# A change to a kernel

A Trainium2 kernel in raw Bass. Each change is traced through the code before it is run; then its result is given, and at the end why.

## The inputs

From the reference program:

~~~python
kernel_name = 'mk_sandwich_d2_jaxref_r8_f2f84b'
~~~

The reference program's inputs, by name, type and shape:

~~~text
L0_attn_x: float32 [4, 512, 256]
L0_attn_W_qkv: float32 [256, 768]
L0_attn_b_qkv: float32 [768]
L0_attn_W_out: float32 [256, 256]
L0_attn_b_out: float32 [256]
L0_ffn_Wr: float32 [32, 256]
L0_ffn_br: float32 [32]
L0_ffn_W1: float32 [32, 128, 256]
L0_ffn_W2: float32 [32, 256, 128]
L0_ffn_Ws1: float32 [256, 256]
L0_ffn_Ws2: float32 [256, 256]
L1_attn_W_attn: float32 [256, 768]
L1_attn_W_proj: float32 [256, 256]
L1_attn_lambda_q1: float32 [256]
L1_attn_lambda_k1: float32 [256]
L1_attn_lambda_q2: float32 [256]
L1_attn_lambda_k2: float32 [256]
L1_ffn_ln_w: float32 [256]
L1_ffn_ff_ln_w: float32 [256]
L1_ffn_wq: float32 [256, 2048]
L1_ffn_wk: float32 [256, 512]
L1_ffn_wv: float32 [256, 512]
L1_ffn_wo: float32 [2048, 256]
L1_ffn_gate_w: float32 [256, 8]
L1_ffn_w1: float32 [8, 256, 896]
L1_ffn_w3: float32 [8, 256, 896]
L1_ffn_w2: float32 [8, 896, 256]
~~~

## The kernel

This version passes the check below. Parts that the changes do not touch are left out, as marked.

~~~python
from contextlib import ExitStack
import concourse.bass as bass
from concourse import mybir
F32 = mybir.dt.float32
F32R = mybir.dt.float32r
BF16 = mybir.dt.bfloat16
U32 = mybir.dt.uint32
I32 = mybir.dt.int32
ALU = mybir.AluOpType
ACT = mybir.ActivationFunctionType
AX = mybir.AxisListType
P = 128
B, S, D = 4, 512, 256
KT = D // P
NQ = S // P
NT = B * NQ
T = B * S
H = 16
QUADS = B * H // 4
HD = D // H
GD, KVH = 128, 4
# ... lines 22 to 30 left out
class Core:
    def __init__(self, nc, ctx):
        self.nc, self.ctx, self.sems = nc, ctx, []
# ... lines 34 to 38 left out
        self.bank = [ctx.enter_context(nc.psum_tensor(f"bank{i}", [P, 512], F32)) for i in range(8)]
    def sb(self, name, shape, dt):
        return self.ctx.enter_context(self.nc.sbuf_tensor(name, shape, dt))
    def sem(self, name):
        self.sems.append(self.nc.alloc_semaphore(name))
        return self.sems[-1]
# ... lines 45 to 52 left out
class Norm:
    def __init__(self, c, ctx, name):
        nc = c.nc
        def sb(n, shape):
            return ctx.enter_context(nc.sbuf_tensor(f"{name}_{n}", shape, F32))
# ... lines 58 to 89 left out
def tile_of(x, b, q):
    return x[:, bass.ds(b * NQ + q, 1), :].rearrange("p a d -> p (a d)")
# ... lines 92 to 96 left out
        block = nc.Block()
        with block:
            @block.sync
            def _(sp):
                sp.dma_start(c.ident[:, :], a["ident"]).then_inc(mask_in, 16)
                sp.dma_start(mask[:, :], a["causal"]).then_inc(mask_in, 16)
                sp.dma_start(before[:, :], a["before"]).then_inc(mask_in, 16)
                sp.dma_start(iota[:, :], a["iota"].partition_broadcast(P)).then_inc(mask_in, 16)
                sp.dma_start(c.x[:, :, :], a["x"].rearrange("b (q p) d -> p (b q) d", p=P)).then_inc(x_in, 16)
                sp.wait_ge(x_in, 16)
            @block.vector
            def _(v):
                v.wait_ge(mask_in, 64)
                nc.vector.tensor_copy(c.identb[:, :], c.ident[:, :]).then_inc(cast, 1)
                nc.vector.tensor_copy(c.causal[:, :], mask[:, :]).then_inc(cast, 1)
            @block.gpsimd
            def _(g):
                g.memset(c.mhalf[:, :], -0.5)
def narrow_projection(c, name, w_qk, w_v, b_qk, b_v, lambdas, q_parts, k_parts, vals):
    nc = c.nc
    with ExitStack() as ctx:
        def sb(n, shape, dt=F32):
            return ctx.enter_context(nc.sbuf_tensor(f"{name}_{n}", shape, dt))
        def sem(n):
            return c.sem(f"{name}_{n}")
# ... lines 122 to 130 left out
        w_in, mul_ready = sem("w_in"), sem("mul_ready")
# ... lines 132 to 142 left out
        block = nc.Block()
# ... lines 144 to 220 left out
            def _(g):
                with g.Fori(0, B) as b:
                    norm.root(g, b)
# ... lines 224 to 285 left out
def grouped_attention(c, name, q_src, k_src, vals, out):
# ... lines 287 to 289 left out
    PRODUCTS = [(0, 0), (0, 1), (1, 0)]
    with ExitStack() as ctx:
        def sb(n, shape, d=F32):
            return ctx.enter_context(nc.sbuf_tensor(f"{name}_{n}", shape, d))
        def sem(n):
            return c.sem(f"{name}_{n}")
# ... lines 296 to 298 left out
        pT = [[sb(f"pT{i}_{part}", [P, NQ, S], F32R) for part in ("high", "low")] for i in range(2)]
        vq = [[sb(f"v{i}_{part}", [P, NQ, GD], F32R) for part in ("high", "low")] for i in range(2)]
        nmax, rsum, rinv = sb("nmax", [P, 8, NQ]), sb("rsum", [P, 8, NQ]), sb("rinv", [P, 8, NQ])
        o_slot = [sb(f"o{i}", [P, S]) for i in range(2)]
        loaded = [sem("loaded0"), sem("loaded1")]
        o_free = [sem("o_free0"), sem("o_free1")]
        scores_done, max_ready, exp_done, scaled, turned, high_ready, low_ready, v_high, v_low, pv_done, o_ready, rinv_ready, last_scaled, spare = (
# ... lines 306 to 314 left out
        block = nc.Block()
# ... lines 316 to 439 left out
            def _(g):
                with g.Fori(0, STEPS // 8) as m:
                    for j in range(8):
                        for qt in range(NQ - 1):
                            g.wait_ge(rinv_ready, NQ * (8 * m + j) + qt + 1)
                            hold(g, spare)
                            tile = probs[j % 2][:, qt, 0:width[qt]]
                            g.tensor_scalar(tile, tile, rinv[:, j, qt:qt + 1], None, ALU.mult).then_inc(scaled, 1)
# ... lines 448 to 485 left out
def narrow_attention(c, name, q_parts, k_parts, vals, out, causal):
# ... lines 487 to 494 left out
    with ExitStack() as ctx:
        def sb(n, shape, d=F32):
            return ctx.enter_context(nc.sbuf_tensor(f"{name}_{n}", shape, d))
        def sem(n):
            return c.sem(f"{name}_{n}")
# ... lines 500 to 509 left out
        oT = sb("oT", [P, S])
        rinv = sb("rinv", [P, NQ, 4])
        loaded = [sem(f"loaded{s}") for s in range(4)]
# ... lines 513 to 520 left out
        block = nc.Block()
        with block:
            @block.sync
            def _(sp):
                def load_quad(quad, s):
                    for j in range(8):
                        for dst, src, part in ((qs[s], q_parts, Q_PART[j]), (ks[s], k_parts, K_PART[j])):
                            sp.dma_start(dst[16 * j:16 * (j + 1), :, :],
                                         src[part, bass.ds(quad, 1), :, :].rearrange("a (u d) s -> d (a u) s", d=HD)
                                         ).then_inc(loaded[s], 16)
                for s in range(4):
                    load_quad(s, s)
                with sp.Fori(1, B) as b:
                    for s in range(4):
                        sp.wait_ge(cols_done, b * (NQ * H) + (4 * NQ * (s + 1) - NQ * H))
                        load_quad(4 * b + s, s)
            @block.tensor
            def _(pe):
                def rows(b, h, qt):
                    s, u, w = h // 4, h % 4, keys(qt)
                    if u == 0 and qt == 0:
                        pe.wait_ge(loaded[s], (b + 1) * 256)
# ... lines 543 to 592 left out
                pe.sem_inc(max_ready, 2)
                pe.sem_inc(o_ready, 2)
                pe.sem_inc(max_turned, 1)
# ... lines 596 to 609 left out
            def _(a):
                def keep_maxima(b, g):
                    a.wait_ge(max_turned, 2 * b + g + 2)
                    nc.scalar.copy(mT[g][:, :], mbank[:, :]).then_inc(mT_ready, 1)
# ... lines 614 to 622 left out
                a.sem_inc(pv_done, 2)
# ... lines 624 to 630 left out
            def _(g):
# ... lines 632 to 635 left out
                def part(i):
                    return mparts[:, :, 8 * i:8 * i + 8].rearrange("p q j -> p j q")
                def split_maxima(n):
# ... lines 639 to 641 left out
                    g.tensor_copy(part(0), nmax[:, :, :]).then_inc(split, 1)
                    g.wait_ge(split, n * 4 + 1)
                    g.tensor_tensor(rest[:, :, :], nmax[:, :, :], part(0), ALU.subtract).then_inc(split, 1)
                    g.wait_ge(split, n * 4 + 2)
                    hold(g, spare)
                    g.tensor_copy(part(1), rest[:, :, :]).then_inc(split, 1)
                    g.wait_ge(split, n * 4 + 3)
                    g.tensor_tensor(part(2), rest[:, :, :], part(1), ALU.subtract).then_inc(split, 1)
                def hold_values(b, quad):
                    g.wait_ge(pv_done, H * b + (1 if quad < 2 else 4))
                    hold(g, spare)
                    g.tensor_copy(vq[quad][:, :, :, 0:HD], vals[:, bass.ds(H * b + 4 * quad, 4), :, :]).then_inc(held, 1)
# ... lines 654 to 659 left out
            def _(v):
# ... lines 661 to 666 left out
                def keep_quad(b, quad):
                    v.wait_ge(pv_done, H * b + 4 * quad + 6)
                    nc.vector.tensor_copy(oT[:, :], obank[quad % 2][:, :]).then_inc(oT_ready, 1)
# ... lines 670 to 690 left out
                nc.vector.tensor_reduce(pick_f[:, :], c.ident[:, 0:24].rearrange("p (t j) -> p j t", t=3), AX.X,
                                        ALU.add).then_inc(pick_ready, 1)
# ... lines 693 to 702 left out
def narrow_output(c, name, attended, w_out, bias, factor):
    nc = c.nc
    with ExitStack() as ctx:
        def sb(n, shape):
            return ctx.enter_context(nc.sbuf_tensor(f"{name}_{n}", shape, F32))
        def sem(n):
            return c.sem(f"{name}_{n}")
        norm = Norm(c, ctx, name)
        w, bias_row = sb("w", [P, KT, D]), sb("bias", [P, D])
        o, oT = sb("o", [P, NQ, D]), sb("oT", [P, KT, S])
        y, t = sb("y", [P, NQ, D]), sb("t", [P, NQ, D])
        w_in, o_ready, tr_done, oT_ready, y_done, y_ready, t_ready, x_ready, spare = (
            sem(n) for n in ("w_in", "o_ready", "tr_done", "oT_ready", "y_done", "y_ready", "t_ready", "x_ready", "spare"))
        tr, py = c.bank[0:2], c.bank[2:4]
        n_w = 1 + (bias is not None)
        block = nc.Block()
        with block:
            @block.sync
            def _(sp):
                sp.dma_start(w[:, :, :], weights(w_out)).then_inc(w_in, 16)
                if bias is not None:
                    sp.dma_start(bias_row[:, :], bias.partition_broadcast(P)).then_inc(w_in, 16)
            @block.gpsimd
            def _(g):
                def keep_o(b):
                    g.wait_ge(tr_done, b * KT + KT)
                    hold(g, spare)
                    g.tensor_copy(o[:, :, :], attended[:, bass.ds(b * NQ, NQ), :]).then_inc(o_ready, 1)
                keep_o(0)
                with g.Fori(0, B - 1) as b:
                    keep_o(b + 1)
                    norm.root(g, b)
                norm.root(g, B - 1)
            @block.tensor
            def _(pe):
# ... lines 738 to 743 left out
                def group(b, last):
                    pe.wait_ge(oT_ready, b * KT + KT)
                    pe.wait_ge(y_ready, b * 2 + 2)
                    for q in range(NQ):
# ... lines 748 to 750 left out
                        if q % 2:
                            mm.then_inc(y_done, 1)
                    if not last:
                        turn(b + 1)
                pe.sem_inc(tr_done, KT)
                pe.sem_inc(y_done, 2)
                pe.sem_inc(y_ready, 2)
                pe.wait_ge(w_in, 16 * n_w)
# ... lines 759 to 763 left out
            def _(a):
                with a.Fori(0, B) as b:
                    for k in range(KT):
                        a.wait_ge(tr_done, b * KT + k + 3)
                        if k == 0:
                            a.wait_ge(y_done, b * 2 + 2)
                        nc.scalar.activation(oT[:, k, :], tr[k][:, :], ACT.Copy, scale=factor).then_inc(oT_ready, 1)
            @block.vector
            def _(v):
                if bias is not None:
                    v.wait_ge(w_in, 16 * n_w)
                with v.Fori(0, B) as b:
                    for i in range(2):
                        v.wait_ge(y_done, b * 2 + i + 3)
# ... lines 778 to 789 left out
def add_normed(c, v, norm, b, tile, t, t_ready, x_ready):
    for q in range(NQ):
        norm.apply(q, t[:, q, :], tile(q)).then_inc(t_ready, 1)
    for q in range(NQ):
        v.wait_ge(t_ready, b * NQ + q + 1)
        c.nc.vector.tensor_tensor(tile_of(c.x, b, q), tile_of(c.x, b, q), t[:, q, :], ALU.add).then_inc(x_ready, 1)
def router_input(c, name, src, rms, col_scale, w_router, bias, n_experts, hT_all, h_all, logits,
                 h_slots=None):
    nc = c.nc
    with ExitStack() as ctx:
        def sb(n, shape):
            return ctx.enter_context(nc.sbuf_tensor(f"{name}_{n}", shape, F32))
        def sem(n):
            return c.sem(f"{name}_{n}")
# ... lines 804 to 808 left out
        w_in, h_ready, tr_done, hT_ready, kept, lg_done, lg_ready, spare = (
            sem(n) for n in ("w_in", "h_ready", "tr_done", "hT_ready", "kept", "lg_done", "lg_ready", "spare"))
# ... lines 811 to 815 left out
        block = nc.Block()
        with block:
            @block.sync
            def _(sp):
                sp.dma_start(w[:, :, :], weights(w_router)).then_inc(w_in, 16)
                if bias is not None:
                    sp.dma_start(row[:, :], bias.partition_broadcast(P)).then_inc(w_in, 16)
                if col_scale is not None:
                    sp.dma_start(col[:, :], col_scale).then_inc(w_in, 16)
                if h_slots is not None:
                    sp.wait_ge(zero_ready, 1)
                    tiles = BLOCKS * SLOTS // P
                    for i in range(0, tiles, 8):
                        n = min(8, tiles - i)
                        sp.dma_start(h_slots[i * P:(i + n) * P, :].rearrange("(i p) d -> p i d", p=P), zero[:, 0:n, :]).then_inc(zeroed, 16)
                    sp.wait_ge(zeroed, 16 * -(-tiles // 8))
            @block.vector
            def _(v):
                if h_slots is not None:
                    nc.vector.memset(zero[:, :, :], 0.0).then_inc(zero_ready, 1)
                v.wait_ge(w_in, 16 * n_w)
                def keep_h(b):
# ... lines 838 to 842 left out
                    for q in range(NQ):
                        norm.apply(q, h[:, q, :], tile_of(src, b, q), rms).then_inc(h_ready, 1)
                def keep_logits(b):
# ... lines 846 to 848 left out
                    if bias is not None:
                        nc.vector.tensor_tensor(dst, lg, row[:, :].unsqueeze(1).to_broadcast([P, NQ, n_experts]),
                                                ALU.add).then_inc(lg_ready, 1)
# ... lines 852 to 859 left out
            def _(g):
                g.sem_inc(kept, kept_per)
                def keep(b):
                    if h_all is not None:
                        g.wait_ge(h_ready, b * NQ + NQ)
                        hold(g, spare)
                        g.tensor_copy(h_all[:, bass.ds(b * NQ, NQ), :], h[:, :, :]).then_inc(kept, 1)
                    for k in range(KT if h_all is None else 0):
                        g.wait_ge(hT_ready, b * KT + k + 1)
                        hold(g, spare)
                        g.tensor_copy(hT_all[:, k, bass.ds(b * S, S)], hT[:, k, :]).then_inc(kept, 1)
                norm.root(g, 0, rms)
                with g.Fori(0, B - 1) as b:
                    norm.root(g, b + 1, rms)
                    keep(b)
                keep(B - 1)
            @block.scalar
            def _(a):
                with a.Fori(0, B) as b:
                    for k in range(KT):
                        a.wait_ge(tr_done, b * KT + k + 3)
                        if h_all is None:
                            a.wait_ge(kept, b * KT + k + 1)
                        if col_scale is None:
                            nc.scalar.copy(hT[:, k, :], tr[k][:, :]).then_inc(hT_ready, 1)
                        else:
                            nc.scalar.activation(hT[:, k, :], tr[k][:, :], ACT.Copy, scale=col[:, k:k + 1]).then_inc(hT_ready, 1)
            @block.tensor
            def _(pe):
                pe.sem_inc(tr_done, KT)
                pe.sem_inc(lg_ready, 1)
                pe.wait_ge(w_in, 16 * n_w)
# ... lines 892 to 913 left out
        self.v, self.sem, self.n = v, sem, 0
# ... lines 915 to 918 left out
def sigmoid_gates(c, name, logits, iota, gates):
    nc = c.nc
    KG, EG = 4, E0 // G0
    with ExitStack() as ctx:
        def sb(n, shape, dt=F32):
            return ctx.enter_context(nc.sbuf_tensor(f"{name}_{n}", shape, dt))
# ... lines 925 to 932 left out
        block = nc.Block()
        with block:
            @block.scalar
            def _(a):
                nc.scalar.activation(ex[:, :, :], logits[:, :, :], ACT.Exp, scale=-1.0).then_inc(ex_ready, 1)
# ... lines 938 to 978 left out
def relu2_experts(c, name, hT, gates, w, acc):
    nc = c.nc
    WC = KT * M0
    PAIRS = E0 // 2
    PRODUCTS = [(0, 0), (0, 1), (1, 0)]
    with ExitStack() as ctx:
        def sb(n, shape, dt=F32):
            return ctx.enter_context(nc.sbuf_tensor(f"{name}_{n}", shape, dt))
        def sem(n):
            return c.sem(f"{name}_{n}")
        ws = [sb(f"w{s}", [P, 2, WC + D]) for s in range(2)]
        wp = [[sb(f"w{s}_{part}", [P, 2, WC + D], F32R) for part in ("high", "low")] for s in range(2)]
        hp = [sb(f"h_{part}", [P, KT, T], F32R) for part in ("high", "low")]
        relu, act = sb("relu", [P, 4, S]), sb("act", [P, 4, S])
        ap = [sb(f"act_{part}", [P, 4, S], F32R) for part in ("high", "low")]
        loaded = [sem("loaded0"), sem("loaded1")]
        h_high, h_low, w_high, w_low, up_done, relu_ready, act_ready, act_high, act_low, y_done, acc_done, zeroed = (
            sem(n) for n in ("h_high", "h_low", "w_high", "w_low", "up", "relu", "act", "act_high", "act_low", "y", "acc", "zeroed"))
        ph, py = c.bank[0:4], c.bank[4:8]
        def ahead(p, u):
            return p + (u + 2) // 8, (u + 2) % 8
        block = nc.Block()
        with block:
            @block.sync
            def _(sp):
                def load(pair, s):
                    sp.dma_start(ws[s][:, :, :], w[bass.ds(pair, 1), :, :, :].rearrange("a p i n -> p (a i) n")).then_inc(loaded[s], 16)
                load(0, 0)
                load(1, 1)
                with sp.Fori(1, PAIRS // 2) as m:
                    for s in range(2):
                        sp.wait_ge(w_low, 2 * m + (s - 1))
                        load(2 * m + s, s)
                sp.wait_ge(w_low, PAIRS - 1)
                load(PAIRS, 0)
            @block.tensor
            def _(pe):
                def up(p, u, s):
                    g, i = u // 2, u % 2
                    if u == 0:
                        pe.wait_ge(w_low, p + 1)
# ... lines 1020 to 1026 left out
                def down(p, u, s):
# ... lines 1028 to 1030 left out
                    for q in range(NQ):
                        for n, (x, y) in enumerate(PRODUCTS):
                            mm = nc.tensor.matmul(py[2 * i + q // 2][:, (q % 2) * D:(q % 2 + 1) * D],
                                                  ap[x][:, u % 4, q * P:(q + 1) * P], wp[s][y][:, i, WC:], start=(n == 0), stop=(n == 2))
                    mm.then_inc(y_done, 1)
# ... lines 1036 to 1049 left out
            def _(a):
                def split_weights(p, s, count, first=False):
                    a.wait_ge(loaded[s], 16 * count)
                    if not first:
                        a.wait_ge(y_done, 8 * p - 7)
                    nc.scalar.copy(wp[s][0][:, :, :], ws[s][:, :, :]).then_inc(w_high, 1)
                def unit(p, u):
# ... lines 1057 to 1059 left out
                    nc.scalar.copy(ap[0][:, u % 4, :], act[:, u % 4, :]).then_inc(act_high, 1)
                split_weights(0, 0, 1, True)
                for g in range(B):
                    for k in range(KT):
                        nc.scalar.copy(hp[0][:, k, g * S:(g + 1) * S], hT[:, k, g * S:(g + 1) * S]).then_inc(h_high, 1)
# ... lines 1065 to 1073 left out
            def _(g):
                def low_weights(p, s):
                    g.wait_ge(w_high, p + 1)
                    g.tensor_tensor(wp[s][1][:, :, :], ws[s][:, :, :], wp[s][0][:, :, :], ALU.subtract).then_inc(w_low, 1)
                def unit(p, u):
                    g.wait_ge(act_high, 8 * p + u + 1)
                    g.tensor_tensor(ap[1][:, u % 4, :], act[:, u % 4, :], ap[0][:, u % 4, :], ALU.subtract).then_inc(act_low, 1)
                low_weights(0, 0)
                with g.Fori(0, PAIRS // 2) as m:
                    for s in range(2):
                        for u in range(8):
                            unit(2 * m + s, u)
                            if u == 4:
                                low_weights(2 * m + s + 1, 1 - s)
                for u in range(8):
                    unit(PAIRS, u)
            @block.vector
            def _(v):
# ... lines 1092 to 1095 left out
                def add(p, u, shared):
                    g, i = u // 2, u % 2
                    v.wait_ge(y_done, 8 * p + u + 1)
                    for q in range(NQ):
                        tile = acc[:, NQ * g + q, :]
                        y = py[2 * i + q // 2][:, (q % 2) * D:(q % 2 + 1) * D]
                        v.wait_ge(acc_done, NQ * (8 * p + u) + (NQ + q + 1))
                        if shared:
                            nc.vector.tensor_tensor(tile, y, tile, ALU.add).then_inc(acc_done, 1)
                        else:
                            gate = gates[:, NQ * g + q, bass.ds(2 * p + i, 1)]
                            nc.vector.scalar_tensor_tensor(out=tile, in0=y, scalar=gate, in1=tile,
                                                           op0=ALU.mult, op1=ALU.add).then_inc(acc_done, 1)
                v.sem_inc(acc_done, 2 * NQ)
                for g in range(B):
                    for k in range(KT):
                        v.wait_ge(h_high, 2 * g + k + 1)
                        nc.vector.tensor_tensor(hp[1][:, k, g * S:(g + 1) * S], hT[:, k, g * S:(g + 1) * S],
                                                hp[0][:, k, g * S:(g + 1) * S], ALU.subtract).then_inc(h_low, 1)
# ... lines 1115 to 1118 left out
                with v.Fori(0, PAIRS // 2) as m:
                    for s in range(2):
                        for u in range(8):
                            square(*ahead(2 * m + s, u))
                            add(2 * m + s, u, False)
                for u in range(8):
                    if u < 6:
                        square(PAIRS, u + 2)
                    add(PAIRS, u, True)
def add_normed_sum(c, name, acc, plus=None):
    nc = c.nc
    with ExitStack() as ctx:
        norm = Norm(c, ctx, name)
        y = ctx.enter_context(nc.sbuf_tensor(f"{name}_y", [P, NQ, D], F32))
        t = ctx.enter_context(nc.sbuf_tensor(f"{name}_t", [P, NQ, D], F32))
        y_ready, t_ready, x_ready = (c.sem(f"{name}_{n}") for n in ("y_ready", "t_ready", "x_ready"))
        block = nc.Block()
        with block:
            @block.vector
            def _(v):
                with v.Fori(0, B) as b:
                    if plus is not None:
                        nc.vector.tensor_tensor(y[:, :, :], acc[:, bass.ds(b * NQ, NQ), :], plus[:, bass.ds(b * NQ, NQ), :],
                                                ALU.add).then_inc(y_ready, 1)
                        v.wait_ge(y_ready, b + 1)
                    def tile(q):
                        return tile_of(acc, b, q) if plus is None else y[:, q, :]
                    norm.statistics(v, b, tile)
                    norm.wait(v, b)
                    add_normed(c, v, norm, b, tile, t, t_ready, x_ready)
            @block.gpsimd
            def _(g):
                with g.Fori(0, B) as b:
                    norm.root(g, b)
def grouped_projection(c, name, a, z, vals, q_dram, k_dram):
# ... lines 1154 to 1156 left out
    with ExitStack() as ctx:
        def sb(n, shape):
            return ctx.enter_context(nc.sbuf_tensor(f"{name}_{n}", shape, F32))
        def sem(n):
            return c.sem(f"{name}_{n}")
# ... lines 1162 to 1168 left out
        w_in, z_ready, h_ready, tr_done, hT_ready, v_done, v_kept, qk_done, swapped, terms, rot_ready, spare = (
            sem(n) for n in ("w_in", "z_ready", "h_ready", "tr_done", "hT_ready", "v_done", "v_kept", "qk_done",
                             "swapped", "terms", "rot_ready", "carry"))
        stored = [sem(f"stored{quad}") for quad in range(5)]
        tr, ps, pv = c.bank[0:2], c.bank[2:6], c.bank[6:8]
        block = nc.Block()
        with block:
            @block.sync
            def _(sp):
                for quad in range(5):
                    sp.sem_inc(stored[quad], 16)
                for dst, src in ((wqk[:, :, :], weights(a["d_wqk"])), (wv[:, :, :], weights(a["d_wv"])),
                                 (col[:, :], a["d_ln"]), (rope[:, :, :, :], a["d_rope"])):
                    sp.dma_start(dst, src).then_inc(w_in, 16)
                with sp.Fori(0, B) as b:
                    for quad in range(5):
                        sp.wait_ge(rot_ready, b * NC + (4 * quad + 4 + 2))
                        if quad < 4:
                            dst = q_dram[bass.ds(4 * b + quad, 1), :, :, :].rearrange("a p u s -> p (a u) s")
                        else:
                            dst = k_dram[bass.ds(4 * b, 4), :, :, :].rearrange("g p u s -> p (g u) s")
# ... lines 1190 to 1193 left out
            def _(v):
                def keep_z(b):
                    norm_x.wait(v, b)
                    for q in range(NQ):
                        norm_x.apply(q, tile_of(z, b, q), tile_of(c.x, b, q)).then_inc(z_ready, 1)
                    v.wait_ge(z_ready, b * NQ + NQ)
                    norm_z.statistics(v, b, lambda q: tile_of(z, b, q), rms=True)
                def keep_h(b):
                    norm_z.wait(v, b)
                    v.wait_ge(tr_done, b * KT + KT)
                    for q in range(NQ):
                        norm_z.apply(q, h[:, q, :], tile_of(z, b, q), rms=True).then_inc(h_ready, 1)
                def group(b, last):
                    if not last:
                        norm_x.statistics(v, b + 1, lambda q: tile_of(c.x, b + 1, q))
# ... lines 1209 to 1217 left out
                v.wait_ge(w_in, 64)
                norm_x.statistics(v, 0, lambda q: tile_of(c.x, 0, q))
# ... lines 1220 to 1225 left out
            def _(g):
                def group(b, last):
                    for cc in range(NC):
# ... lines 1229 to 1231 left out
                        g.tensor_tensor(rot[:, cc, :], xc[:, cc % 2, :], xs[:, cc % 2, :], ALU.add).then_inc(rot_ready, 1)
# ... lines 1233 to 1238 left out
                g.sem_inc(rot_ready, 2)
# ... lines 1240 to 1243 left out
            def _(s):
# ... lines 1245 to 1248 left out
                def group(b, last):
                    for q in range(NQ):
                        s.wait_ge(v_done, b * NQ + (q + 1))
                        hold(s, spare)
                        nc.scalar.copy(vals[:, bass.ds(b * KVH, KVH), q, :],
                                       pv[q % 2][:, :].rearrange("p (g d) -> p g d", d=GD)).then_inc(v_kept, 1)
                    for cc in range(NC):
                        s.wait_ge(qk_done, b * NC + (cc + 1))
                        nc.scalar.copy(xw[0:HALF, cc % 4, :], ps[cc % 4][HALF:P, :])
                        nc.scalar.copy(xw[HALF:P, cc % 4, :], ps[cc % 4][0:HALF, :]).then_inc(swapped, 1)
                    if not last:
                        keep_hT(b + 1)
                s.wait_ge(w_in, 64)
# ... lines 1262 to 1266 left out
            def _(pe):
                def turn(b):
                    for k in range(KT):
                        for q in range(NQ):
                            if k == 0:
                                pe.wait_ge(h_ready, b * NQ + (q + 1))
                            mm = nc.tensor.transpose(tr[k][:, q * P:(q + 1) * P], h[:, q, k * P:(k + 1) * P], c.ident[:, :])
                        mm.then_inc(tr_done, 1)
                def group(b, last):
                    pe.wait_ge(hT_ready, b * KT + KT)
                    for q in range(NQ):
                        if q >= 2:
                            pe.wait_ge(v_kept, b * NQ + (q - 1))
                        for k in range(KT):
                            mm = nc.tensor.matmul(pv[q % 2][:, :], hT[:, k, q * P:(q + 1) * P], wv[:, k, :],
                                                  start=(k == 0), stop=(k == KT - 1))
                        mm.then_inc(v_done, 1)
                    for cc in range(NC):
                        pe.wait_ge(terms, 2 * NC * b + (2 * cc + 2))
                        for k in range(KT):
                            mm = nc.tensor.matmul(ps[cc % 4][:, :], wqk[:, k, cc * P:(cc + 1) * P], hT[:, k, :],
                                                  start=(k == 0), stop=(k == KT - 1))
                        mm.then_inc(qk_done, 1)
                    if not last:
                        turn(b + 1)
                pe.sem_inc(tr_done, KT)
                pe.sem_inc(terms, 8)
                pe.wait_ge(w_in, 64)
                turn(0)
                with pe.Fori(0, B - 1) as b:
                    group(b, False)
# ... lines 1298 to 1347 stand in the diff
    with ExitStack() as ctx:
        def sb(n, shape, dt=F32):
            return ctx.enter_context(nc.sbuf_tensor(f"{name}_{n}", shape, dt))
        top, idx, idxf = sb("top", [P, NT, 8]), sb("idx", [P, NT, 8], U32), sb("idxf", [P, NT, 8])
        diff, ex, den = sb("diff", [P, NT]), sb("ex", [P, NT]), sb("den", [P, NT])
        diff_ready, ex_ready, step = (c.sem(f"{name}_{n}") for n in ("diff", "ex", "step"))
        block = nc.Block()
        with block:
            @block.scalar
            def _(a):
                a.wait_ge(diff_ready, 1)
                nc.scalar.activation(ex[:, :], diff[:, :], ACT.Exp).then_inc(ex_ready, 1)
            @block.vector
            def _(v):
                nv = nc.vector
                link = Chain(v, step).link
                for t in range(NT):
                    ins = nv.max(top[:, t, :], logits[:, t, :])
                link(ins)
                nv.tensor_tensor(diff[:, :], top[:, :, 1], top[:, :, 0], ALU.subtract).then_inc(diff_ready, 1)
                for t in range(NT):
                    ins = nv.max_index(idx[:, t, :], top[:, t, :], logits[:, t, :])
                link(ins)
                link(nv.tensor_copy(idxf[:, :, :], idx[:, :, :]))
                link(nv.tensor_tensor(eq[:, :, :, :], idxf[:, :, 0:K].unsqueeze(2).to_broadcast([P, NT, E1, K]),
                                      iota[:, 0:E1].unsqueeze(1).unsqueeze(3).to_broadcast([P, NT, E1, K]), ALU.is_equal))
                v.wait_ge(ex_ready, 1)
                link(nv.tensor_scalar(den[:, :], ex[:, :], 1.0, None, ALU.add))
                link(nv.reciprocal(pair[:, :, 0], den[:, :]))
                link(nv.tensor_tensor(pair[:, :, 1], pair[:, :, 0], ex[:, :], ALU.mult))
def routed_slots(c, name, eq, before, iota, pos, block_expert):
    nc = c.nc
    with ExitStack() as ctx:
        def sb(n, shape, dt=F32):
            return ctx.enter_context(nc.sbuf_tensor(f"{name}_{n}", shape, dt))
# ... lines 1383 to 1390 left out
        rank, tile_total = c.bank[0], c.bank[1]
        block = nc.Block()
        with block:
            @block.gpsimd
            def _(g):
                g.memset(ones[:, :], 1.0).then_inc(ones_ready, 1)
            @block.tensor
            def _(pe):
                pe.wait_ge(ones_ready, 1)
                pe.wait_ge(chosen_ready, 1)
                flat = chosen[:, :, :].rearrange("p t e -> p (t e)")
                nc.tensor.matmul(rank[:, 0:NT * E1], before[:, :], flat, start=True, stop=True)
                nc.tensor.matmul(tile_total[:, 0:NT * E1], ones[:, :], flat, start=True, stop=True).then_inc(counted, 1)
            @block.vector
            def _(v):
                nv = nc.vector
                link = Chain(v, step).link
                nv.tensor_reduce(chosen[:, :, :], eq[:, :, :, :], AX.X, ALU.add).then_inc(chosen_ready, 1)
# ... lines 1409 to 1412 left out
                for i, d in enumerate((1, 2, 4, 8)):
                    dst = cum[i % 2]
                    link(nv.tensor_copy(dst[:, 0:d, :], src[:, 0:d, :]))
                    link(nv.tensor_tensor(dst[:, d:, :], src[:, d:, :], src[:, 0:NT - d, :], ALU.add))
# ... lines 1417 to 1420 left out
                link(nv.tensor_reduce(nb[:, :], above[:, :, :], AX.X, ALU.add))
                blocks = nb
                for i, d in enumerate((1, 2, 4)):
                    dst = off[i % 2]
                    link(nv.tensor_copy(dst[:, 0:d], blocks[:, 0:d]))
                    link(nv.tensor_tensor(dst[:, d:], blocks[:, d:], blocks[:, 0:E1 - d], ALU.add))
                    blocks = dst
                first = off[1]
                link(nv.tensor_tensor(first[:, :], blocks[:, :], nb[:, :], ALU.subtract))
                link(nv.tensor_tensor(base[:, :, :], src[:, :, :], total[:, :, :], ALU.subtract))
                link(nv.tensor_tensor(base[:, :, :].rearrange("p t e -> p (t e)"), rank[:, 0:NT * E1],
                                      base[:, :, :].rearrange("p t e -> p (t e)"), ALU.add))
                link(nv.tensor_scalar(off[0][:, :], first[:, :], float(SLOTS), None, ALU.mult))
                link(nv.tensor_tensor(base[:, :, :], base[:, :, :], off[0][:, :].unsqueeze(1).to_broadcast([P, NT, E1]), ALU.add))
                for k in range(2):
                    link(nv.tensor_tensor(prod[:, :, :], base[:, :, :], eq[:, :, :, k], ALU.mult))
                    link(nv.tensor_reduce(posf[:, k, :], prod[:, :, :], AX.X, ALU.add))
# ... lines 1438 to 1440 left out
                link(nv.tensor_reduce(eb[:, :], cmp[:, :, :], AX.X, ALU.add))
                link(nv.tensor_scalar(eb[:, :], eb[:, :], -1.0, None, ALU.add))
                link(nv.tensor_copy(block_expert[:, :], eb[:, :]))
def scatter_rows(c, name, h, pos, h_slots):
    nc = c.nc
    done = c.sem(f"{name}_done")
    block = nc.Block()
    with block:
        @block.gpsimd
        def _(g):
            for t in range(NT):
                for k in range(2):
                    g.indirect_dma_start(h_slots[:, :], bass.IndirectOffsetOnAxis(ap=pos[k][:, t:t + 1], axis=0),
                                         h[:, t, :], None).then_inc(done, 16)
            g.wait_ge(done, 16 * 2 * NT)
def swiglu_blocks(c, name, h_slots, y_slots, w, col_scale, block_expert):
# ... lines 1457 to 1461 left out
    with ExitStack() as ctx:
        def sb(n, shape):
            return ctx.enter_context(nc.sbuf_tensor(f"{name}_{n}", shape, F32))
        def sem(n):
            return c.sem(f"{name}_{n}")
# ... lines 1467 to 1472 left out
        w_in, h_in, y_free = ([sem(f"{n}{s}") for s in range(2)] for n in ("w_in", "h_in", "y_free"))
        col_in, tr_done, hT_ready, up_done, silu_ready, act_ready, y_done, y_ready = (
            sem(n) for n in ("col_in", "tr", "hT", "up", "silu", "act", "y_done", "y_ready"))
        ph, py, tr = c.bank[0:4], c.bank[4:6], c.bank[6]
        block = nc.Block()
        with block:
            @block.sync
            def _(sp):
                def load(j, s):
                    expert = sp.value_load(block_expert[0:1, bass.ds(j, 1)], min_val=0, max_val=E1 - 1)
                    sp.dma_start(hs[s][:, :, :], h_slots[bass.ds(j * SLOTS, SLOTS), :].rearrange("(i p) d -> p i d", p=P)).then_inc(h_in[s], 16)
                    sp.dma_start(ws[s][:, :], w[bass.ds(expert, 1), :, :].rearrange("a p n -> p (a n)")).then_inc(w_in[s], 16)
                def store(j, s):
                    sp.wait_ge(y_ready, j + 1)
                    sp.dma_start(y_slots[bass.ds(j * SLOTS, SLOTS), :].rearrange("(i p) d -> p i d", p=P), ys[s][:, :, :]).then_inc(y_free[s], 16)
                for s in range(2):
                    sp.sem_inc(y_free[s], 16)
                sp.dma_start(col[:, :], col_scale).then_inc(col_in, 16)
                load(0, 0)
                load(1, 1)
                with sp.Fori(1, BLOCKS // 2) as m:
                    for s in range(2):
                        sp.wait_ge(y_done, 2 * m + (s - 1))
                        load(2 * m + s, s)
                        store(2 * m + (s - 2), s)
                sp.wait_ge(y_done, LAST - 1)
                load(LAST, 0)
# ... lines 1500 to 1504 left out
            def _(pe):
# ... lines 1506 to 1511 left out
                def experts(m, s, following):
# ... lines 1513 to 1515 left out
                    pe.wait_ge(w_in[s], 16 * m + 16)
# ... lines 1517 to 1526 left out
                    for i in range(NI):
                        for f in range(FC1):
                            if i == 0:
                                pe.wait_ge(act_ready, FC1 * j + (f + 1))
                            mm = nc.tensor.matmul(py[s][:, i * D:(i + 1) * D], act[:, f, i * P:(i + 1) * P], down[:, f, :],
                                                  start=(f == 0), stop=(f == FC1 - 1))
                    mm.then_inc(y_done, 1)
# ... lines 1534 to 1556 left out
            def _(v):
                def experts(m, s):
                    j = 2 * m + s
                    for f in range(FC1):
                        v.wait_ge(silu_ready, FC1 * j + (f + 1))
                        nc.vector.tensor_tensor(act[:, f, :], ph[f % 4][:, SLOTS:], silu[:, f % 4, :], ALU.mult).then_inc(act_ready, 1)
                    v.wait_ge(y_done, j + 1)
                    v.wait_ge(y_free[s], 16 * m + 16)
                    nc.vector.tensor_copy(ys[s][:, :, :].rearrange("p i d -> p (i d)"), py[s][:, :]).then_inc(y_ready, 1)
                with v.Fori(0, BLOCKS // 2) as m:
                    for s in range(2):
                        experts(m, s)
                experts(LAST // 2, 0)
def combine(c, name, y_slots, pos, pair, z):
    nc = c.nc
    with ExitStack() as ctx:
        def sb(n, shape):
            return ctx.enter_context(nc.sbuf_tensor(f"{name}_{n}", shape, F32))
# ... lines 1575 to 1579 left out
        block = nc.Block()
        with block:
            @block.gpsimd
            def _(g):
                for b in range(B):
                    for i in range(NQ * b, NQ * b + NQ):
                        for k in range(2):
                            g.indirect_dma_start(got[k][:, i, :], None, y_slots[:, :],
                                                 bass.IndirectOffsetOnAxis(ap=pos[k][:, i:i + 1], axis=0)).then_inc(in_[b], 16)
                    if b:
                        norm.root(g, b - 1)
                norm.root(g, B - 1)
            @block.vector
            def _(v):
                for b in range(B):
                    v.wait_ge(in_[b], 16 * 2 * NQ)
                    for q in range(NQ):
                        i = b * NQ + q
                        nc.vector.scalar_tensor_tensor(out=y[:, q, :], in0=got[0][:, i, :], scalar=pair[:, i, 0:1], in1=z[:, i, :],
                                                       op0=ALU.mult, op1=ALU.add).then_inc(y_ready, 1)
                    for q in range(NQ):
                        i = b * NQ + q
                        v.wait_ge(y_ready, 2 * NQ * b + q + 1)
                        nc.vector.scalar_tensor_tensor(out=y[:, q, :], in0=got[1][:, i, :], scalar=pair[:, i, 1:2], in1=y[:, q, :],
                                                       op0=ALU.mult, op1=ALU.add).then_inc(y_ready, 1)
# ... lines 1605 to 1608 left out
def build(nc, a, out):
    with ExitStack() as ctx:
        c = Core(nc, ctx)
        iota = c.sb("iota", [P, E0], F32)
        before = c.sb("before", [P, P], F32)
# ... lines 1614 to 1616 left out
        with ExitStack() as stage:
            vals = stage.enter_context(nc.sbuf_tensor("a_vals", [P, B * H, NQ, HD], F32))
            attended = stage.enter_context(nc.sbuf_tensor("a_attended", [P, NT, D], F32))
# ... lines 1620 to 1623 left out
        with ExitStack() as stage:
            def sb(n, shape):
                return stage.enter_context(nc.sbuf_tensor(n, shape, F32))
# ... lines 1627 to 1642 left out
        o_dram = nc.dram_tensor("o_dram", [B * H, GD, S], F32, kind="Internal").ap()
# ... lines 1644 to 1650 left out
        with ExitStack() as stage:
            def sb(n, shape):
                return stage.enter_context(nc.sbuf_tensor(n, shape, F32))
# ... lines 1654 to 1671 left out
            def _(sp):
                sp.dma_start(out.rearrange("b (q p) d -> p (b q) d", p=P), c.x[:, :, :]).then_inc(done, 16)
                sp.wait_ge(done, 16)
# ... lines 1675 to 1729 left out
~~~

## The check

Each version is built for the chip and then run in the instruction-level simulator with its race detector on. The run must end, and the outputs must be finite and agree with the reference within bounds. A version can fail by a data race, a semaphore race, a deadlock, NaN or inf, wrong values, a read of memory that it has not written, or a refusal by the build. The simulator fills memory that was never written with NaN and refuses most reads of bytes that still belong to an earlier tile.

## Change 1, to the kernel above

~~~diff
--- before.py
+++ after.py
@@ -1298,50 +1298,83 @@
                 group(B - 1, True)
 def grouped_output(c, name, o_dram, w_out, z):
     nc = c.nc
+    PRODUCTS = [(0, 0), (0, 1), (1, 0)]
+    GROUPS = [(b, i) for b in range(B) for i in range(4)]
     with ExitStack() as ctx:
-        def sb(n, shape):
-            return ctx.enter_context(nc.sbuf_tensor(f"{name}_{n}", shape, F32))
+        def sb(n, shape, dt=F32):
+            return ctx.enter_context(nc.sbuf_tensor(f"{name}_{n}", shape, dt))
         def sem(n):
             return c.sem(f"{name}_{n}")
         w = sb("w", [P, H, D])
-        oT = [sb(f"oT{i}", [P, H, S]) for i in range(2)]
-        w_in, y_done, z_ready = sem("w_in"), sem("y_done"), sem("z_ready")
-        loaded = [[sem(f"loaded{s}_{i}") for i in range(4)] for s in range(2)]
-        py = c.bank[0:4]
+        wp = [sb(f"w_{part}", [P, H, D], F32R) for part in ("high", "low")]
+        oT = [sb(f"oT{i}", [P, 4, S]) for i in range(4)]
+        op = [[sb(f"oT{i}_{part}", [P, 4, S], F32R) for part in ("high", "low")] for i in range(2)]
+        w_in, loaded = ([sem(f"{n}{i}") for i in range(4)] for n in ("w_in", "loaded"))
+        w_high, w_low, high_ready, low_ready, used, y_done, z_ready = (
+            sem(n) for n in ("w_high", "w_low", "high", "low", "used", "y_done", "z_ready"))
         block = nc.Block()
         with block:
             @block.sync
             def _(sp):
-                def load(b, s):
-                    for i in range(4):
-                        sp.dma_start(oT[s][:, 4 * i:4 * i + 4, :], o_dram[bass.ds(b * H + 4 * i, 4), :, :].rearrange(
-                            "h p t -> p h t")).then_inc(loaded[s][i], 16)
-                sp.dma_start(w[:, :, :], w_out.rearrange("(h p) n -> p h n", p=P)).then_inc(w_in, 16)
-                load(0, 0)
-                load(1, 1)
-                for b in range(2, B):
-                    sp.wait_ge(y_done, NQ * (b - 1))
-                    load(b, b % 2)
+                for b, i in GROUPS:
+                    if b == 0:
+                        sp.dma_start(w[:, 4 * i:4 * i + 4, :], w_out.rearrange("(h p) n -> p h n", p=P)[:, 4 * i:4 * i + 4, :]
+                                     ).then_inc(w_in[i], 16)
+                    else:
+                        sp.wait_ge(low_ready, 4 * b + i - 3)
+                    sp.dma_start(oT[i][:, :, :], o_dram[b * H + 4 * i:b * H + 4 * i + 4, :, :].rearrange("h p t -> p h t")
+                                 ).then_inc(loaded[i], 16)
+            @block.scalar
+            def _(a):
+                for b, i in GROUPS:
+                    n = 4 * b + i
+                    if b == 0:
+                        a.wait_ge(w_in[i], 16)
+                        nc.scalar.copy(wp[0][:, 4 * i:4 * i + 4, :], w[:, 4 * i:4 * i + 4, :]).then_inc(w_high, 1)
+                    a.wait_ge(loaded[i], 16 * b + 16)
+                    if n >= 2:
+                        a.wait_ge(used, n - 1)
+                    nc.scalar.copy(op[i % 2][0][:, :, :], oT[i][:, :, :]).then_inc(high_ready, 1)
+            @block.vector
+            def _(v):
+                def add(b):
+                    for q in range(NQ):
+                        v.wait_ge(y_done, NQ * b + q + 1)
+                        nc.vector.tensor_tensor(z[:, NQ * b + q, :], c.bank[4 * (b % 2) + q][:, 0:D], z[:, NQ * b + q, :],
+                                                ALU.add).then_inc(z_ready, 1)
+                for b, i in GROUPS:
+                    if b == 0:
+                        v.wait_ge(w_high, i + 1)
+                        nc.vector.tensor_tensor(wp[1][:, 4 * i:4 * i + 4, :], w[:, 4 * i:4 * i + 4, :],
+                                                wp[0][:, 4 * i:4 * i + 4, :], ALU.subtract).then_inc(w_low, 1)
+                    v.wait_ge(high_ready, 4 * b + i + 1)
+                    nc.vector.tensor_tensor(op[i % 2][1][:, :, :], oT[i][:, :, :], op[i % 2][0][:, :, :], ALU.subtract
+                                            ).then_inc(low_ready, 1)
+                    if b and i == 1:
+                        add(b - 1)
+                add(B - 1)
             @block.tensor
             def _(pe):
-                pe.sem_inc(z_ready, NQ)
-                pe.wait_ge(w_in, 16)
+                pe.sem_inc(z_ready, 2 * NQ)
                 with pe.Fori(0, B // 2) as m:
                     for s in range(2):
-                        for q in range(NQ):
-                            pe.wait_ge(z_ready, NQ * (2 * m + s) + q + 1)
-                            for h in range(H):
-                                if q == 0 and h % 4 == 0:
-                                    pe.wait_ge(loaded[s][h // 4], 16 * m + 16)
-                                mm = nc.tensor.matmul(py[q][:, 0:D], oT[s][:, h, q * P:(q + 1) * P], w[:, h, :],
-                                                      start=(h == 0), stop=(h == H - 1))
-                            mm.then_inc(y_done, 1)
-            @block.vector
-            def _(v):
-                with v.Fori(0, B) as b:
-                    for q in range(NQ):
-                        v.wait_ge(y_done, b * NQ + (q + 1))
-                        nc.vector.tensor_tensor(tile_of(z, b, q), py[q][:, 0:D], tile_of(z, b, q), ALU.add).then_inc(z_ready, 1)
+                        for i in range(4):
+                            pe.wait_ge(w_low, i + 1)
+                            pe.wait_ge(low_ready, 8 * m + (4 * s + i + 1))
+                            for q in range(NQ):
+                                if i == 0:
+                                    pe.wait_ge(z_ready, NQ * (2 * m + s) + q + 1)
+                                for h in range(4):
+                                    for k, (x, y) in enumerate(PRODUCTS):
+                                        mm = nc.tensor.matmul(c.bank[4 * s + q][:, 0:D], op[i % 2][x][:, h, q * P:(q + 1) * P],
+                                                              wp[y][:, 4 * i + h, :], start=(i == 0 and h == 0 and k == 0),
+                                                              stop=(i == 3 and h == 3 and k == 2))
+                                if i == 3:
+                                    mm.then_inc(y_done, 1)
+                            if i != 3:
+                                mm.then_inc(used, 1)
+                            else:
+                                pe.sem_inc(used, 1)
 def two_highest(c, name, logits, iota, eq, pair):
     nc = c.nc
     K = 2
~~~

### Trace

1. The diff in order. The header adds PRODUCTS and the 16-entry GROUPS, since B=4. The buffers become `w`, `wp` high/low, four `oT` of [P,4,S] and `op[2][2]`. The semaphores become `w_in[4]`, `loaded[4]`, `w_high`, `w_low`, `high_ready`, `low_ready`, `used`, `y_done`, `z_ready`. The sync block loads quarters of `w` and one `oT[i]` per group. A new scalar block makes the high parts. The vector block makes the low parts and adds `z`. The tensor block issues three products per head into `c.bank[4*s+q]` and counts `used`.

2. Space. `w` is 16·256·4 = 16 KiB and `wp` is 32 KiB. The four `oT` tiles take 8 KiB each, 32 KiB together. The four `op` tiles take another 32 KiB. The stage uses 112 KiB per partition, where it used 16+64 = 80 KiB. The buffers that surround the call are partly left out, so no exact total can be formed. Nothing printed puts it near the limit.

3. Is an `oT[i]` refill safe? Group n=4b+i is loaded after `low_ready >= 4b+i-3` = n-3, which is completion of the low part of group n-4. For n=4 that is 1, group 0. For n=15 it is 12, group 11. The vector subtraction reads `oT[i]` last and itself waits on `high_ready`, so the scalar read is over too. The DMA counts are exact: `loaded[i]` has a single DMA in flight, with `16*b+16` waited each time. `w_in[i]` receives 16 once.

4. Reads of weights. `w_high >= i+1` precedes the vector subtraction, and `w_low >= i+1` precedes the matmuls of group i. F32R outputs from `scalar.copy` and `tensor_tensor` match what `relu2_experts` does with `wp`. Both matmul operands are F32R. The dropped low·low product is small, as in the experts.

5. PSUM. Each matmul writes 256 fp32 columns, 1 KiB inside one 2 KiB bank. For s=0 the banks are 0 to 3, for s=1 they are 4 to 7. `start` is true only at i=0, h=0, k=0. The groups open together for different q lie in different banks, so no first matmul clears another group's written bits. `stop` falls on i=3, h=3, k=2.

6. Is bank reuse ordered? PE first adds 8 to `z_ready`. Batch 0 waits 1 to 4 and batch 1 waits 5 to 8. Batch 2 waits 9 to 12, which are the four results of `add(0)`. Batch 3 waits 13 to 16, from `add(1)`. `add(b)` reads after `y_done >= 4b+q+1`, which is attached to the last matmul of that q. The first vector increment follows `y_done`, and therefore PE's initial increment. This closes.

7. Can the order deadlock? `add(0)` stands after low part 5. High part 5 waits `used >= 4`, which needs only groups 0 to 3. Group 8 on PE waits for `add(0)`, already reached after low 5. `add(1)` follows low 9, which needs `used >= 8`, groups 0 to 7. The tail `add(3)` needs only group 15. No cycle appears.

8. Now the reuse of `op[i % 2]`. Group n overwrites what group n-2 was multiplying from. The scalar engine has `if n >= 2: a.wait_ge(used, n - 1)`. For n=2 the wait is 1, from group 0. For n=3 it is 2, from group 1. Both come from `mm.then_inc(used, 1)`, attached to the last matmul of the group. Matmuls complete in program order, so those counts mean the reads are over.

9. Group 3 has i=3, so the count comes from `pe.sem_inc(used, 1)`. Is that a completion count? It is a separate instruction on PE, attached to no matmul. The PSUM page of the Trainium skill says that semaphore operations are sequencer-only instructions. The sequencer waits for earlier engine instructions to be dispatched, not finished, so such an increment can fire with the matmul in flight. PE holds a queue 64 deep, and group 3 issues 4·4·3 = 48 matmuls.

10. Follow n=5 (b=1, i=1). The scalar waits for `loaded[1] >= 32` and `used >= 4`. The fourth count is the bare `sem_inc` after group 3. The scalar then runs `nc.scalar.copy(op[1][0][:, :, :], ...)`. Group 3 reads `op[3 % 2]` = `op[1]`, and its last matmul but one for q=3 takes `op[1][0][:, 3, 384:512]`. The copy and the last matmuls of group 3 touch the same bytes.

11. Does another wait close this? The scalar never waits on `y_done`. `loaded[1]` for n=5 depends on `low_ready >= 2`, which concerns group 1 only. `high_ready` has no dependence on PE besides `used`. The vector's low write for n=5 follows `high_ready >= 6`, and `add(0)` with its `y_done` wait is placed after that write. So `op[1][1]` is exposed in the same manner. No printed line orders group 3's completion before either write.

12. The same hole recurs at n=9 (`used >= 8`, group 7) and n=13 (`used >= 12`, group 11). There is also a counting side. The wait `used >= 3` of n=4 is meant for group 2's matmul increment, while group 3's sequencer increment could supply the third count before group 2's completion. With 48 matmuls of group 3 fitting inside the 64-deep queue, that is conceivable, and it is a semaphore race on the same root.

13. Weighing. Loads, weights, banks, `z_ready` and values close. The fault is `pe.sem_inc(used, 1)` standing for completion of the i=3 matmuls. Its direct effect is an unordered write by ScalarE over `op[1]` against TensorE reads, first at n=5, where the wait is satisfied by precisely that increment. The ambiguous count is less direct, since it needs group 2 still unfinished. The forecast is a data race, with a semaphore race report as the nearest alternative.

Verdict before the run: it fails with a data race (chance of passing: 17 in 100).

### Result

The version failed with a semaphore race.

~~~text
SemaphoreRace: PE (I-13764) increments semaphore 157:d_out_used from 3 to 4 and is not ordered after Activation (I-13422)'s wait for it >= 3, which can be met by PE (I-13711) (incremented it to 3) and also by this update: on hardware the wait may pass after either.
~~~

## Trying a fix

Step 12 found it. PE I-13764 is group 3's bare `sem_inc`, raising `used` from 3 to 4; I-13711 is group 2's matmul increment; I-13422 is ScalarE's wait for group 4. Group 3's reuse must wait on a completion count, which `y_done` already supplies, so `used` keeps matmul increments only.

~~~diff
--- before.py
+++ after.py
@@ -1334,5 +1334,8 @@
                     a.wait_ge(loaded[i], 16 * b + 16)
                     if n >= 2:
-                        a.wait_ge(used, n - 1)
+                        if i == 1:
+                            a.wait_ge(y_done, NQ * b)
+                        else:
+                            a.wait_ge(used, 3 * b + max(i - 1, 0))
                     nc.scalar.copy(op[i % 2][0][:, :, :], oT[i][:, :, :]).then_inc(high_ready, 1)
             @block.vector
@@ -1374,6 +1377,4 @@
                             if i != 3:
                                 mm.then_inc(used, 1)
-                            else:
-                                pe.sem_inc(used, 1)
 def two_highest(c, name, logits, iota, eq, pair):
     nc = c.nc
~~~

Each batch now adds 3 to `used`. The waits for i = 0, 2, 3 become 3b, 3b+1, 3b+2, naming group n-2. For i = 1 the wait `y_done >= 4b` names the last matmul of the previous batch, which also covers the write of `op[1][1]`. The new risk is a miscount or a cycle, but group 4b+1 needs only groups up to 4b-1, and `add(b - 1)` still follows it. Space is unchanged. A second hidden fault is the remaining risk. Chance of passing: 89 in 100.

The patched version passed the check.

The run confirms that the two hunks together pass; neither was run alone, and the patched version was not run on a chip. The patch cures the fault. The wait `y_done >= 4b` is met by the last matmul of the group whose buffer is reused, so it adds no more order than the reuse needs. No overlap and no part of the change is given up.

## Why change 1 failed

An increment that a wait did not count is safe when it is ordered after the wait, or after the increments that the wait counted. At n=4 group 3's bare increment is neither.

The wait on `used` is meant for group 2. Group 3 on PE waits for `w_low >= 4` and `low_ready >= 4`, and nothing of n=4 feeds either, so its increment is not ordered after the wait. Nor is it ordered after group 2's completion, by the rule of the PSUM page that step 9 cites.

Before the change there was no `used`. A buffer was refilled after `sp.wait_ge(y_done, NQ * (b - 1))`, and every `y_done` increment was attached to a matmul.

In the patched version the increment that takes `used` from 3 to 4 belongs to group 4, which needs `low_ready >= 5` and so follows n=4's copy.

By the skill page a chip is exposed too: the copy could overwrite `op[0]` or `op[1]` while matmuls read it (not run).

The trace in hindsight. Step 13 went wrong. It called the ambiguous count "less direct, since it needs group 2 still unfinished" and put the `op[1]` overwrite at n=5 first, although step 12 had already found the reported fault.

Two things were not checked. The n=4 wait comes before n=5 in the scalar block's order. A semaphore race also needs only that two unordered increments can meet one wait, not that the early one is probable. Asking whether group 3 depends on n=4's copy would have settled the first half: `pe.wait_ge(low_ready, 8 * m + (4 * s + i + 1))` gives 4, and n=4 produces the fifth. Step 9 settles the other half, that the bare increment does not wait for group 2's matmuls to complete.

The data race of steps 10 and 11 follows from the skill page but is not named by the message. The patched version does not have it, because n=5 there waits for `y_done >= 4`.

To carry over. When one semaphore receives both matmul-attached increments and a bare PE `sem_inc`, check each wait for whether the bare increment can arrive before the attached one it should follow. The same question applies to any increment that a `wait_ge` does not count: it is safe when it is ordered after the wait or after the increments that the wait counted. Report that ambiguity at the first such wait, before any overwrite that it permits later.
